# A change to a kernel

A Trainium2 kernel in raw Bass. Each change is traced through the code before it is run; then its result is given, and at the end why.

## The inputs

From the reference program:

~~~python
kernel_name = 'mk_cond_seq_d2_seqx_r2_6e005e'
~~~

The reference program's inputs, by name, type and shape:

~~~text
x: float32 [2, 2048, 512]
cond_1024: float32 [2, 512]
mask_BxSxSx11_ik0: int32 [2, 2048, 2048, 11]
L0_cond_Wq: float32 [512, 512]
L0_cond_bq: float32 [512]
L0_cond_Wk: float32 [512, 512]
L0_cond_bk: float32 [512]
L0_cond_Wv: float32 [512, 512]
L0_cond_bv: float32 [512]
L0_cond_Wo: float32 [512, 512]
L0_cond_bo: float32 [512]
L0_cond_Wln1: float32 [512, 1024]
L0_cond_bln1: float32 [1024]
L0_cond_Wln2: float32 [512, 1024]
L0_cond_bln2: float32 [1024]
L0_cond_W1: float32 [512, 2048]
L0_cond_b1: float32 [2048]
L0_cond_W2: float32 [2048, 512]
L0_cond_b2: float32 [512]
L1_cond_W_self: float32 [512, 1024]
L1_cond_b_self: float32 [512]
L1_cond_w_bias: float32 [11]
L1_cond_b_bias: float32 []
L1_cond_Wq: float32 [2, 512, 512]
L1_cond_bq: float32 [2, 512]
L1_cond_Wk: float32 [2, 512, 512]
L1_cond_bk: float32 [2, 512]
L1_cond_Wout: float32 [2, 16, 32, 512]
L1_cond_bout: float32 [2, 512]
~~~

## The kernel

This version passes the check below. Parts that the changes do not touch are left out, as marked.

~~~python
from contextlib import ExitStack
import numpy as np
import concourse.bass as bass
from concourse import mybir
F32 = mybir.dt.float32
F32R = mybir.dt.float32r
I32 = mybir.dt.int32
ALU = mybir.AluOpType
ACT = mybir.ActivationFunctionType
AX = mybir.AxisListType
B, S, D = 2, 2048, 512
H, HD = 16, 32
FF = 4 * D
NK = D // 128
# ... lines 15 to 18 left out
SCALE = 1.0 / float(np.sqrt(HD))
CH = 512
NCH = S // CH
NC8 = B * NCH
NF = FF // 128
NQ = NC8 * NF
NT = B * S // 128
NU = B * (H // 4) * NCH
NGRP = 16 * NU
# ... lines 28 to 51 stand in the diff
        self.uses = []
        for p in range(NGRP // 2):
            v, f = divmod(p, 8)
            if f == 6 and v + 1 < NU:
                self.use(("row", v + 1))
# ... lines 57 to 63 stand in the diff
        self.bank[what] = 3 + len(self.uses) % 4
        self.before[what] = self.uses[-4] if len(self.uses) > 3 else None
        self.uses.append(what)
class Front:
    def __init__(self, nc, sems, which, xin, hf, hp, shared):
        self.pe, self.act, self.dve, self.pool = nc.tensor, nc.scalar, nc.vector, nc.gpsimd
        self.which, self.xin, self.hf, self.hp = which, xin, hf, hp
        self.ps, self.ident, self.sc1, self.mhalf, self.bst, self.mv, self.ve, self.rstd, self.s_ssv, self.s_mh = shared
        self.first = NC8 * which
        (self.s_x, self.s_stats, self.s_aggr, self.s_var, self.s_rstd, self.s_norm, self.s_turn, self.s_hf, self.s_hi,
         self.s_lo) = sems
    def dve_stats(self, ci, ts):
        dve, c = self.dve, self.first + ci
# ... lines 77 to 83 left out
    def pool_rstd(self, ci):
        pool, s, c = self.pool, ci % 2, self.first + ci
        pool.wait_ge(self.s_aggr, NK * (c + 1))
        pool.tensor_scalar(self.ve[:, s, :], self.mv[:, s, :, 1], EPS, None, ALU.add).then_inc(self.s_var, 1)
# ... lines 88 to 90 left out
    def dve_scale(self, ci, ts):
        dve, s = self.dve, ci % 2
        dve.wait_ge(self.s_rstd, self.first + ci + 1)
# ... lines 94 to 96 left out
    def pe_turn(self, ci, k, bank):
        pe, c = self.pe, self.first + ci
# ... lines 99 to 106 left out
    def act_turn(self, ci, k, bank):
        act, q, w, b = self.act, NK * (self.first + ci) + k, self.which, ci // NCH
# ... lines 109 to 112 left out
        act.activation(self.hf[:, k % 2, :], self.ps[:, bank, :], ACT.Identity, bias=self.sc1[:, w, 1, k, b:b + 1],
                       scale=self.sc1[:, w, 0, k, b:b + 1]).then_inc(self.s_hf, 1)
    def dve_turn(self, ci, k):
        dve, q, hp, hf = self.dve, NK * (self.first + ci) + k, self.hp[ci % 2], self.hf[:, k % 2, :]
# ... lines 117 to 120 left out
def program(nc, a):
    pe, act, dve, pool, sp = nc.tensor, nc.scalar, nc.vector, nc.gpsimd, nc.sync
    qk_d = nc.dram_tensor("qk_d", [B, 4, D, S], F32, kind="Internal").ap()
    v_d = nc.dram_tensor("v_d", [4 * B, 128, S // 128, 128], F32, kind="Internal").ap()
    ao_d = nc.dram_tensor("ao_d", [NT, 128, D], F32, kind="Internal").ap()
    x2_d = nc.dram_tensor("x2_d", [B * S, D], F32, kind="Internal").ap()
    x3_d = nc.dram_tensor("x3_d", [B * S, D], F32, kind="Internal").ap()
# ... lines 128 to 133 left out
    with ExitStack() as ctx:
        cursor = [(nc.sbuf_base + 31) // 32 * 32]
        def sem(name):
            return ctx.enter_context(nc.semaphore(name))
        def place(name, shape, at, dt=F32):
            return nc.alloc_sbuf_tensor_at(name, list(shape), dt, offset=at)
        def take(name, shape, dt=F32):
            at = cursor[0]
            cursor[0] += (4 * int(np.prod(shape[1:])) + 31) // 32 * 32
            return place(name, shape, at, dt)
        ps = ctx.enter_context(nc.psum_tensor("ps", [128, 8, 512], F32))
# ... lines 145 to 152 left out
        s_ident, s_mh, s_ssp, s_ssv = sem("s_ident"), sem("s_mh"), sem("s_ssp"), sem("s_ssv")
        s_wln = [sem(f"s_wln{i}") for i in range(4)]
        s_sml = [sem(f"s_sml{i}") for i in range(2)]
        s_wh, s_wlo = sem("s_wh"), sem("s_wlo")
        fsems = [sem(n) for n in ("s_x", "s_stats", "s_aggr", "s_var", "s_rstd", "s_norm", "s_turn", "s_hf", "s_hi", "s_lo")]
        shared = (ps, ident, sc1, mhalf, bst, mv, ve, rstd, s_ssv, s_mh)
        ring = Ring()
        top = nc.sbuf_top // 32 * 32
        wln = place("wln", [128, 2, NK, 2 * D], top - 32768)
        ksb = [place("ks0", [128, 4, S], top - 32768, F32R), None]
        qsb = take("qs", [128, 3, 4, CH], F32R)
# ... lines 164 to 166 left out
        after_q = cursor[0]
# ... lines 168 to 171 left out
        hpa1 = take("hpa1", [128, 2, NK, CH], F32R)
        hpa0 = take("hpa0", [128, 2, NK, CH], F32R)
        fa = Front(nc, fsems, 0, take("xina", [128, NK, D]), take("hfa", [128, 2, CH]), [hpa0, hpa1], shared)
        wtmp = take("wtmpa", [128, 4, D])
        wqkv = [take("w" + n, [128, 2, NK, D], F32R) for n in "qkv"]
        st = take("st", [128, 8, CH], F32R)
        vst = take("vst", [128, 4, D])
        pad = take("pad", [128, CH])
        s_wt = [sem(f"s_wt{j}") for j in range(4)]
        s_bias = sem("s_bias")
        s_pad = sem("s_pad")
        s_kd = [sem(f"s_kd{i}") for i in range(2)]
        s_qd = [sem(f"s_qd{i}") for i in range(4)]
        s_md, s_mm, s_mr, s_nm, s_nt, s_nh = (sem(n) for n in ("s_md", "s_mm", "s_mr", "s_nm", "s_nt", "s_nh"))
        s_qst = [sem(f"s_qst{i}") for i in range(8)]
        s_vst = [sem(f"s_vst{i}") for i in range(4)]
# ... lines 188 to 206 stand in the diff
            sem(n) for n in ("s_sc", "s_exp", "s_pv", "s_add", "s_end", "s_accs", "s_accv", "s_rec", "s_an", "s_on",
                             "s_wo"))
        def sp_load_ss(i, ns):
            for n in ns:
                sp.dma_start(wln[:, i, :, 256 * n:256 * n + 256],
# ... lines 212 to 223 left out
        def dve_scale_shift(i, k, bank):
            dve.wait_ge(s_sml[i], 32 - 16 * i)
            dve.wait_ge(s_ssp, 2 * (NK * i + k + 1))
            for half in range(2):
                n = NK * half + k
                dve.tensor_scalar(sc1[:, i, half, k, :], ps[:, bank, 2 * n:2 * n + 2], bln[:, i, n:n + 1],
                                  1.0 - half, ALU.add, ALU.add).then_inc(s_ssv, 1)
        def pe_early(step):
# ... lines 232 to 238 left out
            v, n = divmod(u, 64)
            hq, kc = divmod(n, 4)
# ... lines 241 to 247 left out
            pe.matmul(ps[:, 6 + u % 2, :], qsb[0:96, v, hq // 4, 128 * (hq % 4):128 * (hq % 4) + 128],
                      ksb[0][0:96, hq // 4, CH * kc:CH * kc + CH], start=True, stop=True).then_inc(s_mm, 1)
        def dve_early(step):
            if step == 64:
                dve_row_max(0)
            elif step == 65:
                dve_row_split(0, 6)
            else:
                u = step - step // 64 * 2
                v, n = divmod(u, 64)
# ... lines 258 to 273 left out
        def sp_row(v):
            sp.wait_ge(s_nh, 2 * v + 2)
            sp.wait_ge(s_pad, 32)
            for r in range(2):
                sp.dma_start(qsb[96 + r:97 + r, v % 3, :, :].bitcast(F32), nmr[:, r, :].bitcast(F32)).then_inc(s_md, 16)
        def pe_bank_free(what):
            if ring.before[what] is None:
                if ring.bank[what] < 6:
                    pe.wait_ge(s_vev, 4 * NC8 - 5 + ring.bank[what])
                return
            kind, n = ring.before[what]
            if kind == "max":
                pe.wait_ge(s_mr, n + 1)
            elif kind == "row":
# ... lines 288 to 290 left out
        def pe_max(u):
            v, n = divmod(u, 64)
            w = v // NCH
            hq, kc = divmod(n, 4)
# ... lines 295 to 298 left out
            pe.matmul(ps[:, ring.bank["max", u], :], qsb[0:96, v % 3, hq // 4, 128 * (hq % 4):128 * (hq % 4) + 128],
                      ksb[w % 2][0:96, hq // 4, CH * kc:CH * kc + CH], start=True, stop=True).then_inc(s_mm, 1)
# ... lines 301 to 304 left out
        def dve_max(u):
            v, n = divmod(u, 64)
# ... lines 307 to 315 left out
        def load_q(eng, v):
            w, qc = divmod(v, NCH)
            b, f = w // 4, 128 * (w % 4)
            for r, part in enumerate((0, 0, 1)):
                eng.dma_start(qsb[32 * r:32 * r + 32, v % 3, :, :].bitcast(F32),
                             qk_d[b, part, f:f + 128, CH * qc:CH * qc + CH].rearrange("(h e) s -> e h s", e=HD)
                             ).then_inc(s_qd[v % 3], 16)
        def pe_out_free(nb):
            if nb < 4:
                return
            ci, r = divmod(nb - 4, 12)
# ... lines 327 to 330 left out
        def pe_qkv():
# ... lines 332 to 341 left out
            for ci in range(NC8):
# ... lines 343 to 346 left out
                for j in range(12):
                    nb = 12 * ci + j
                    bank = 2 + nb % 4
                    if 4 <= j < 8 and ci + 1 < NC8:
                        fa.pe_turn(ci + 1, j - 4, j % 2)
                    w = wqkv[j // 4]
                    if ci == 0 and j % 4 == 0:
                        pe.wait_ge(s_wlo, 4 * (j // 4) + 4)
# ... lines 355 to 374 left out
        def dve_split(n, lo, src, hi):
            dve.wait_ge(s_wh, n + 1)
            dve.tensor_tensor(lo, src, hi.bitcast(F32), ALU.subtract).then_inc(s_wlo, 1)
        def act_qkv():
# ... lines 379 to 384 left out
            for ci in range(NC8):
                for j in range(8):
                    if j >= 4 and ci + 1 < NC8:
# ... lines 388 to 396 left out
                    if ci == NCH and j in (3, 5, 7):
                        if j == 3:
                            for i in range(8):
                                act.wait_ge(s_qst[i], 128)
                            act.wait_ge(s_pad, 32)
                        load_k(act, 0, j // 2 - 1, 0)
                        load_k(act, 0, j // 2 - 1, 1)
                    if ci == NCH + 1 and j in (1, 3, 5):
                        load_q(act, j // 2)
        def dve_qkv():
# ... lines 407 to 423 left out
            for ci in range(NC8):
# ... lines 425 to 427 left out
                for j in range(12):
                    if j < 8 and ci + 1 < NC8:
                        if j < 2 and ci:
                            fa.dve_stats(ci + 1, (2 * j, 2 * j + 1))
                        elif 2 <= j < 4 and ci:
                            fa.dve_scale(ci + 1, (2 * j - 4, 2 * j - 3))
                        elif j >= 4:
# ... lines 435 to 442 left out
                    if j < 8:
# ... lines 444 to 449 left out
                        dve.scalar_tensor_tensor(
                            out=st[:, r1, :], in0=ps[:, bank, :], scalar=bqk[:, j // 4, j % 4:j % 4 + 1],
                            in1=st[:, r1 - 1, :].bitcast(F32), op0=ALU.add, op1=ALU.subtract).then_inc(s_ql, 1)
                    else:
                        t = j - 8
                        dve.wait_ge(s_vm, 4 * ci + t + 1)
                        if ci:
                            dve.wait_ge(s_vst[t], 16 * ci)
                        dve.tensor_tensor(vst[:, t, :], ps[:, bank, :], bvB[:, :], ALU.add).then_inc(s_vev, 1)
        def pool_qkv():
# ... lines 460 to 466 left out
            for ci in range(NC8 - 1):
                fa.pool_rstd(ci + 1)
                if ci == 1:
                    pool.wait_ge(s_ssv, 16)
                    pool.wait_ge(s_ssp, 16)
                    pool.dma_start(ksb[0][96:128, :, :].bitcast(F32).rearrange("p h (c n) -> p (h c) n", n=CH),
                                   pad[96:128, :].unsqueeze(1).to_broadcast([32, 16, CH])).then_inc(s_pad, 16)
                    pool.dma_start(qsb[96:128, :, :, :].bitcast(F32).rearrange("p s h n -> p (s h) n"),
                                   pad[96:128, :].unsqueeze(1).to_broadcast([32, 12, CH])).then_inc(s_pad, 16)
        def sp_load_x(ci):
            if ci:
# ... lines 478 to 485 stand in the diff
            sp.dma_start(bln[:, 0, :], a["bln1c"]).then_inc(s_sml[0], 16)
            sp_load_x(0)
            sp_load_ss(0, (0, 2))
            sp.dma_start(ident[:, :], a["c_ident"]).then_inc(s_ident, 16)
            sp_load_ss(0, (1, 3))
            sp.dma_start(bln[:, 1, :], a["bln2c"]).then_inc(s_sml[1], 16)
            for i, name in enumerate(("Wq", "Wk", "Wv")):
# ... lines 493 to 498 left out
                for k in range(NK):
                    if i:
                        sp.wait_ge(s_wlo, 4 * i + k - 3)
                    sp.dma_start(wtmp[:, k, :], ktiles(a[name])[:, k, :]).then_inc(s_wt[k], 16)
            sp_load_ss(1, (0, 2, 1, 3))
            for ci in range(NC8):
                b, c = divmod(ci, NCH)
                for j in range(12):
                    if ci == NC8 - 1 and j == 4:
                        for t in range(4):
# ... lines 509 to 515 stand in the diff
                        step += 3
                        if step - 3 <= 65 < step:
                            sp_row(0)
                    if j < 8:
                        u = 8 * ci + j
                        for x, done in ((0, s_qh), (1, s_ql)):
                            r = 2 * (u % 4) + x
                            sp.wait_ge(done, u + 1)
                            sp.dma_start(qk_d[b, 2 * (j // 4) + x, 128 * (j % 4):128 * (j % 4) + 128,
                                              CH * c:CH * c + CH], st[:, r, :].bitcast(F32)).then_inc(s_qst[r], 16)
                    else:
                        sp.wait_ge(s_vev, 4 * ci + j - 7)
                        sp.dma_start(v_d[4 * b:4 * b + 4, :, 4 * c + j - 8, :].rearrange("w p e -> p w e"),
                                     vst[:, j - 8, :].rearrange("p (w e) -> p w e", w=4)).then_inc(s_vst[j - 8], 16)
        def qkv_over(eng):
            eng.wait_ge(s_vm, 4 * NC8)
            eng.wait_ge(s_vev, 4 * NC8)
            eng.wait_ge(s_qh, 8 * NC8)
            for r in range(8):
                eng.wait_ge(s_qst[r], 32 * NC8)
            for t in range(4):
                eng.wait_ge(s_vst[t], 16 * NC8)
        last_max = 64 * NU - 1
        more = 64 * (NU - 1)
        def score_bank(n):
            return n % 3 if n < more else (1, 2, 0, ring.bank["max", last_max], ring.bank["row", NU - 1])[(n - more) % 5]
        def pe_scores(g, hh):
            v, kt = divmod(g, 16)
            w, n = v // NCH, 4 * g + hh
            if kt == 0 and hh == 0:
# ... lines 546 to 548 left out
                pe.wait_ge(s_pad, 48 if w else 32)
            if n >= more + 5:
                pe.wait_ge(s_exp, n - 4)
            elif n == more + 4:
                pe.wait_ge(s_nh, 2 * NU)
            elif n == more + 3:
                pe.wait_ge(s_mr, last_max + 1)
            elif n >= 3:
                pe.wait_ge(s_exp, n - 2)
            pe.matmul(ps[:, score_bank(n), :], ksb[w % 2][:, hh, 128 * kt:128 * kt + 128], qsb[:, v % 3, hh, :],
# ... lines 559 to 590 stand in the diff
            pe.wait_ge(s_vev, 4 * NC8 - 3)
            for p in range(NGRP // 2):
                v, f = divmod(p, 8)
                if f == 6 and v + 1 < NU:
                    pe_row(v + 1)
                for i in range(8):
                    u = EARLY - 2 + 8 * p + i
                    if u < 64 * NU:
                        pe_max(u)
                    pe_scores(2 * p + i // 4, i % 4)
# ... lines 601 to 633 stand in the diff
                act.wait_ge(s_an, v - 1)
            act.activation(accv[:, v % 2, :], ps[:, 7, :], ACT.Copy).then_inc(s_accv, 1)
        def act_attention():
            for p in range(NGRP // 2):
                v, f = divmod(p, 8)
# ... lines 639 to 642 left out
                if v == NU - 1 and f in (4, 5):
                    act_out_turn(f - 4)
            act_values(NU - 1)
        def dve_sums(v):
            dve.wait_ge(s_end, v + 1)
            if v >= 2:
                dve.wait_ge(s_ao, 16 * (v - 1))
            dve.tensor_copy(accs[:, v % 2, :], ps[:, ring.bank["sums", v], :]).then_inc(s_accs, 1)
        def dve_recip(v):
            dve.wait_ge(s_accs, v + 1)
            dve.reciprocal(accs[:, v % 2, :], accs[:, v % 2, :]).then_inc(s_rec, 1)
# ... lines 654 to 666 stand in the diff
            dve_split(12 + k, wo[:, 1, k, :], wtmpo[:, k, :], wo[:, 0, k, :])
        def dve_attention():
            for p in range(NGRP // 2):
                v, f = divmod(p, 8)
                if f == 6 and v + 1 < NU:
                    dve_row_split(v + 1, ring.bank["row", v + 1])
# ... lines 673 to 679 stand in the diff
                    if u < 64 * NU:
                        dve_max(u)
                        if u % 64 == 63:
                            dve_row_max(u // 64)
                if f == 0 and v >= 2:
                    dve_recip(v - 2)
                if f == 3 and v == NU - 1:
# ... lines 687 to 693 stand in the diff
        def pool_values(v):
            pool.wait_ge(s_rec, v + 1)
            pool.wait_ge(s_accv, v + 1)
            pool.tensor_tensor(accs[:, v % 2, :], accv[:, v % 2, :], accs[:, v % 2, :], ALU.mult).then_inc(s_an, 1)
        def pool_attention():
            pool.memset(ones[:, :], 1.0).then_inc(s_on, 1)
            qkv_over(pool)
            pool.wait_ge(s_pad, 32)
# ... lines 702 to 728 stand in the diff
        def sp_store_ao(v):
            w, qc = divmod(v, NCH)
            b, k = divmod(w, 4)
            t0 = 16 * b + 4 * qc
            sp.wait_ge(s_an, v + 1)
# ... lines 734 to 737 left out
        def sp_attention():
            qkv_over(sp)
            for p in range(NGRP // 2):
                v, f = divmod(p, 8)
                w, c = v // NCH + 1, v % NCH
                if f == 2 and v >= 1 and v + 2 < NU:
                    sp.wait_ge(s_sc, 64 * v + 16)
# ... lines 745 to 747 left out
                if f == 6 and v + 1 < NU:
                    sp_row(v + 1)
                if f == 6 and v == NU - 1:
                    sp_store_ao(v - 1)
                if v + NCH - c < NU and c < 2 and f in (1, 3, 4):
                    i = 3 * c + (1, 3, 4).index(f)
# ... lines 754 to 767 stand in the diff
                    for t in range(3):
                        sp_load_ao(t)
                    for t in range(2):
                        sp_load_residual(t)
        at1 = base
# ... lines 773 to 778 left out
        hfb = take("hfb", [128, 2, CH])
        hpb0 = take("hpb0", [128, 2, NK, CH], F32R)
        b1c = take("b1c", [128, NF])
        after_f = cursor[0]
        boB = place("boB", [128, D], chain_end - 10368)
        wtb = place("wtb", [128, 3, D], after_w - 16384)
# ... lines 785 to 787 left out
        aT = place("aT", [128, 2, 2, D], base + 16384, F32R)
        assert cursor[0] <= top - 16384
        cursor[0] = after_f
        hpb1 = take("hpb1", [128, 2, NK, CH], F32R)
        fb = Front(nc, fsems, 1, xinb, hfb, [hpb0, hpb1], shared)
        s_a3 = [sem(f"s_a3{i}") for i in range(3)]
        s_x3 = [sem(f"s_x3{i}") for i in range(5)]
        s_x2 = [sem(f"s_x2{i}") for i in range(5)]
        s_oh, s_ol, s_om, s_ob, s_oo = (sem(n) for n in ("s_oh", "s_ol", "s_om", "s_ob", "s_oo"))
        def ff_part(n):
            c0, k = divmod(n, 8)
# ... lines 799 to 802 left out
            if t >= 3:
                sp.wait_ge(s_ol, t - 2)
            if t % 4 == 0:
                sp.wait_ge(s_ao, 16 * (16 * (t // 16) + 13 + t % 16 // 4))
            sp.dma_start(ao[:, t % 3, :], ao_d[t]).then_inc(s_a3[t % 3], 16)
# ... lines 808 to 813 stand in the diff
            if k < 4:
                src = ktiles(a["W1"])[:, k, 512 * c0:512 * c0 + 512]
            else:
                src = ktiles(a["W2"])[:, 4 * c0 + k - 4, :]
            if n >= 8:
                if n >= 12:
                    sp.wait_ge(s_wlo, n + 13)
            elif n < 3:
                sp.wait_ge(s_end, NU)
            else:
                sp.wait_ge(s_wlo, n + 14)
# ... lines 825 to 838 left out
        def sp_load_x2(ci):
            sp.dma_start(fb.xin[:, :, :],
                         x2_d[CH * ci:CH * ci + CH, :].rearrange("(t p) d -> p t d", p=128)).then_inc(fb.s_x, 16)
        def sp_out():
            for t in range(NT):
# ... lines 844 to 859 left out
                elif t == 7:
                    sp_store_ao(NU - 1)
        def pe_out_tile(t):
            bank = (1, 2, 0)[t % 3]
            if t == 0:
                pe.wait_ge(s_wlo, 16)
            if 16 <= t < 20:
                if t == 16:
                    pe.wait_ge(s_accs, NU)
                    pe.wait_ge(s_accv, NU)
# ... lines 870 to 873 left out
            else:
                pe.wait_ge(s_exp, 64 * NU - 3 + t)
# ... lines 876 to 900 left out
        def dve_out():
            for t in range(NT):
                dve.wait_ge(s_om, t + 1)
                dve.wait_ge(s_ob, t + 1)
                dve.tensor_tensor(x2[:, t % 5, :], ps[:, (1, 2, 0)[t % 3], :], x2[:, t % 5, :], ALU.add).then_inc(s_oo, 1)
                if t == 0:
                    dve_sums(NU - 1)
                if t + 2 < NT:
                    dve_out_turn(t + 2)
                if t == 2:
                    dve_recip(NU - 1)
# ... lines 912 to 919 left out
        def pool_out():
            pool.wait_ge(s_bias, 64)
            for t in range(NT):
                if t == 6:
                    pool_values(NU - 1)
# ... lines 925 to 927 left out
                pool.tensor_tensor(x2[:, t % 5, :], x2[:, t % 5, :], boB[:, :], ALU.add).then_inc(s_ob, 1)
        def out_over(eng):
            eng.wait_ge(s_om, NT)
            eng.wait_ge(s_oo, NT)
            eng.wait_ge(s_wlo, 24)
            eng.wait_ge(s_bias, 80)
            eng.wait_ge(fb.s_lo, NK * (fb.first + 1))
# ... lines 935 to 937 left out
        g32 = take("g32", [128, 3, CH])
        gp = take("gp", [128, 2, 2, CH], F32R)
        res = take("res", [128, 4, D])
        wtf = take("wtf", [128, 4, D])
        s_f1, s_g, s_gh, s_gl, s_f2, s_rb, s_ro = (sem(n) for n in (
            "s_f1", "s_g", "s_gh", "s_gl", "s_f2", "s_rb", "s_ro"))
        s_rd, n_rd = s_qd, [3 * ((NU + 2 - i) // 3) for i in range(3)] + [0]
        s_rs, n_rs = s_vst, NC8
        def home(name, at):
            return place(name, [128, NK, 512], at)[:, :, :]
# ... lines 948 to 952 left out
        x40 = place("x40", [NB, D], nc.sbuf_top - 2048)
        spot, spots = [0], ((at2 + 65536, 28672), (at2 + 65536 + 69760, 9056))
        def early(name, *shape, dt=F32):
# ... lines 956 to 961 left out
            return place(name, shape, at, dt)[(slice(None),) * len(shape)]
# ... lines 963 to 974 left out
        gm_ = {(0, 0): place("gm00", [128, NK, 320], at2 + 16384), (1, 0): place("gm10", [128, NK, 320], at1 + 49152),
               (0, 1): place("gm01", [128, NK, 320], at1 + 54272), (1, 1): place("gm11", [128, NK, 320], at1 + 59392)}
        s_cw_wc, s_cw_wv, s_cw_k0, s_cw_q0, s_cw_k1, s_cw_q1, s_cw_nat, s_cw_o0 = s_qst
        n_cw = 32 * NC8 + 16
        s_cw_o1, s_small, s_x40 = sem("s_cw_o1"), sem("s_small"), sem("s_x40")
        (s_xT, s_xTc, s_nz, s_nzm, s_nzb, s_prep, s_qt, s_qtc, s_kvm, s_kv, s_rowm, s_rhi,
         s_rlo, s_khm, s_kh, s_gmm, s_gma, s_gmd, s_ggm, s_ggh, s_ggl, s_vwm, s_vw, s_wvh, s_wvl) = (
            sem(n) for n in ("s_xT", "s_xTc", "s_nz", "s_nzm", "s_nzb", "s_prep",
# ... lines 983 to 985 left out
        LAST = NC8 - 1
        def pe_ff1(q):
            ci, f = divmod(q, NF)
            hp, r = fb.hp[ci % 2], q % 2
            if f == 0:
                pe.wait_ge(fb.s_lo, NK * (fb.first + ci + 1))
            if ci == 0 and f % 4 == 0:
                pe.wait_ge(s_wlo, 20 + 2 * f)
# ... lines 994 to 1000 left out
        def pe_ff2(q):
            ci, f = divmod(q, NF)
            pe.wait_ge(s_gl, q + 1)
            if ci == 0 and f % 4 == 0:
                pe.wait_ge(s_wlo, 24 + 2 * f)
# ... lines 1006 to 1027 left out
        def pe_graph_start(f):
            if f == 1:
                pe.wait_ge(fb.s_lo, NK * (fb.first + NC8))
# ... lines 1031 to 1034 left out
            elif f == 2:
# ... lines 1036 to 1038 left out
            elif f == 6:
# ... lines 1040 to 1054 left out
            elif f in (7, 8):
# ... lines 1056 to 1064 left out
            elif f == 9:
                pe.wait_ge(s_rlo, 1)
                pe_kh(0, 7)
            elif f in (10, 11):
                for kin in (2 * f - 20, 2 * f - 19):
                    if kin == 0:
                        pe.wait_ge(s_rlo, 4)
                    elif kin == 1:
                        pe.wait_ge(s_kh, 2)
                    elif kin == 2:
# ... lines 1075 to 1078 left out
        def pe_ff():
            out_over(pe)
            pe_ff1(0)
            for q in range(NQ):
                ci, f = divmod(q, NF)
                if 8 <= f < 12 and ci + 1 < NC8:
# ... lines 1085 to 1098 left out
        def act_graph_start(f):
# ... lines 1100 to 1102 left out
            elif f in (7, 8):
                act_rows(f - 7, 14 - f, D)
            elif f in (10, 11):
                act_gm(0, 0, 2 * f - 19, 7, 2 * f - 18)
        def act_ff():
            out_over(act)
            act.wait_ge(s_bias, 96)
            for q in range(NQ + 1):
                if q > 1:
                    ci, f = divmod(q - 2, NF)
                    if ci == LAST:
                        act_graph_start(f)
                if q:
                    ci, f = divmod(q - 1, NF)
                    if 8 <= f < 12 and ci + 1 < NC8:
# ... lines 1118 to 1136 left out
        def dve_rows(i, b, bank, c0, w):
# ... lines 1138 to 1143 left out
            dve.scalar_tensor_tensor(out=rows[:, b, c0:c0 + w], in0=hi, scalar=sel[:, 0:1], in1=lo, op0=ALU.mult,
                                     op1=ALU.add).then_inc(s_rlo, 1)
        def dve_kh(d, bank):
            dve.wait_ge(s_khm, d + 1)
            dve.tensor_tensor(khT[:, d, :, :], ps[:, bank, 0:NK * NB].rearrange("p (k n) -> p k n", n=NB),
                              colb[:, 3 + d, :].unsqueeze(2).to_broadcast([128, NK, NB]), ALU.add).then_inc(s_kht, 1)
# ... lines 1150 to 1159 left out
        s_kht = sem("s_kht")
        def dve_graph_start(f):
            if f == 1:
                dve.wait_ge(s_x40, 32)
                dve.tensor_reduce(nz40[:, 0:1], x40[0:NB, :], AX.X, ALU.add).then_inc(s_nz, 1)
                dve.wait_ge(s_nz, 1)
                dve.tensor_scalar(nz40[:, 1:2], nz40[:, 0:1], 0.0, None, ALU.not_equal).then_inc(s_nz, 1)
            elif f == 2:
                dve.wait_ge(s_nzm, 1)
                dve.tensor_copy(nzb, ps[:, 7, 0:NB]).then_inc(s_nzb, 1)
            elif f == 6:
# ... lines 1171 to 1180 left out
                dve.tensor_tensor(kvt, kvt, colb[:, 0, :].unsqueeze(2).to_broadcast([128, NK, NB]),
                                  ALU.add).then_inc(s_kv, 1)
                dve.wait_ge(s_kv, 2)
                dve.wait_ge(s_kvm, 1)
                dve.tensor_tensor(kvT, kvt, ps[:, 6, 0:NK * NB].rearrange("p (k n) -> p k n", n=NB),
                                  ALU.add).then_inc(s_kv, 1)
            elif f in (7, 8):
                dve_rows(f - 7, f - 7, 14 - f, 0, D)
            elif f == 9:
                dve_kh(0, 7)
            elif f in (10, 11):
                dve_gm(0, 0, 2 * f - 20, 6, 2 * f - 19)
        def dve_ff():
            out_over(dve)
            dve_gelu(0)
            for q in range(NQ):
                ci, f = divmod(q, NF)
                if ci + 1 < NC8:
# ... lines 1199 to 1210 left out
                if f == NF - 1:
                    for t in range(4):
                        dve.wait_ge(s_f2, 4 * q + t + 1)
                        dve.wait_ge(s_rb, 4 * ci + t + 1)
                        dve.tensor_tensor(res[:, t, :], ps[:, t, :], res[:, t, :], ALU.add).then_inc(s_ro, 1)
                if ci == LAST:
                    dve_graph_start(f)
        def pool_graph_start(f):
# ... lines 1219 to 1223 left out
            elif f == 2:
# ... lines 1225 to 1229 left out
            elif f == 6:
# ... lines 1231 to 1243 left out
        def pool_ff():
            out_over(pool)
            pool.wait_ge(s_bias, 96)
            for ci in range(NC8):
                for t in range(4):
                    pool.wait_ge(s_rd[t], 16 * (n_rd[t] + ci + 1))
                    pool.tensor_tensor(res[:, t, :], res[:, t, :], b2B[:, :], ALU.add).then_inc(s_rb, 1)
                if ci + 1 < NC8:
                    fb.pool_rstd(ci + 1)
            pool.wait_ge(fb.s_lo, NK * (fb.first + NC8))
            for f in (1, 2, 6):
                pool_graph_start(f)
        def sp_graph_weights(f):
# ... lines 1257 to 1261 left out
            elif f == 7:
# ... lines 1263 to 1271 left out
        def sp_graph_start(f):
            if f == 0:
                sp.wait_ge(fb.s_lo, NK * (fb.first + NC8))
# ... lines 1275 to 1277 left out
                for b in range(B):
                    sp.dma_start(x40[NG * b:NG * b + NG, :], x3_d[S * b:S * b + NG, :]).then_inc(s_x40, 16)
# ... lines 1280 to 1289 left out
        def sp_ff():
# ... lines 1291 to 1294 left out
            for q in range(NQ):
# ... lines 1296 to 1305 left out
                if f == 2 and ci + 1 < NC8:
                    sp.wait_ge(fb.s_turn, NK * (fb.first + ci + 1))
# ... lines 1308 to 1316 left out
        def ff_over(eng):
            eng.wait_ge(s_f1, NQ)
            eng.wait_ge(s_f2, 4 * NQ)
            eng.wait_ge(s_ro, 4 * NC8)
# ... lines 1321 to 1447 left out
        (s_nz1, s_zs, s_nzv, s_tx, s_xh, s_xl, s_tz, s_zT, s_edge, s_score, s_self, s_af, s_mx, s_sub, s_ex, s_sm,
         s_rc, s_w, s_tw, s_wT, s_hd, s_out) = (
            sem(n) for n in ("s_nz1", "s_zs", "s_nzv", "s_tx", "s_xh", "s_xl", "s_tz", "s_zT", "s_edge", "s_score",
                             "s_self", "s_af", "s_mx", "s_sub", "s_ex", "s_sm", "s_rc", "s_w", "s_tw", "s_wT", "s_hd",
                             "s_out"))
        def weights_read(eng):
            eng.wait_ge(s_gmm, 16)
            for t in range(4):
                eng.wait_ge(s_rs[t], 16 * (n_rs + NC8))
# ... lines 1457 to 1574 left out
        def act_graph():
# ... lines 1576 to 1580 left out
            for t in range(-1, NT):
# ... lines 1582 to 1586 left out
                if t + 1 < NT:
# ... lines 1588 to 1590 left out
                    act.activation(ex[:, (t + 1) % 2, :], af[:, (t + 1) % 2, :], ACT.Exp).then_inc(s_ex, 1)
# ... lines 1592 to 1605 left out
        def dve_edges(t):
# ... lines 1607 to 1611 left out
            dve.tensor_reduce(deg[:, :], av, AX.X, ALU.add).then_inc(s_edge, 1)
# ... lines 1613 to 1616 left out
            dve.tensor_reduce(vb[:, :], awv, AX.X, ALU.add).then_inc(s_edge, 1)
# ... lines 1618 to 1620 left out
            dve.scalar_tensor_tensor(out=c2[:, t % 2, :], in0=vb[:, :], scalar=wbB[:, 11:12], in1=ms[:, :],
                                     op0=ALU.add, op1=ALU.add).then_inc(s_edge, 1)
        def groups(v):
            return v.rearrange("p (g m) -> p g m", m=NG)
        def dve_soft1(t):
# ... lines 1626 to 1631 left out
            for d in range(2):
                dve.tensor_tensor(a4[:, :, d, :], ps[:, 1 + d, 0:320].rearrange("p (h m) -> p h m", m=NG),
                                  c2[:, j, 20 * d:20 * d + 20].unsqueeze(1).to_broadcast([128, H, NG]),
                                  ALU.add).then_inc(s_af, 1)
# ... lines 1636 to 1639 left out
        def dve_soft2(t):
            j = t % 2
            dve.wait_ge(s_ex, t + 1)
            dve.tensor_reduce(sm[:, j, :], groups(ex[:, j, :]), AX.X, ALU.add).then_inc(s_sm, 1)
# ... lines 1644 to 1647 left out
        def dve_graph_out(t):
# ... lines 1649 to 1651 left out
            dve.scalar_tensor_tensor(out=ot[:, t % 3, :], in0=ps[:, 3 + t % 2, :], scalar=0.0, in1=xt[:, t % NX, :],
                                     op0=ALU.max, op1=ALU.add).then_inc(s_out, 1)
# ... lines 1654 to 1753 left out
~~~

## The check

Each version is built for the chip and then run in the instruction-level simulator with its race detector on. The run must end, and the outputs must be finite and agree with the reference within bounds. A version can fail by a data race, a semaphore race, a deadlock, NaN or inf, wrong values, a read of memory that it has not written, or a refusal by the build. The simulator fills memory that was never written with NaN and refuses most reads of bytes that still belong to an earlier tile.

## Change 1, to the kernel above

~~~diff
--- before.py
+++ after.py
@@ -28,24 +28,34 @@
 TRI = ((0, 0), (0, 1), (1, 0))
 HG = ((0, 3), (3, 3), (6, 3), (9, 3), (12, 2), (14, 2))
 EARLY = 84
-ADD_DMA = (1, 2, 4, 6, 8, 10, 12)
-ADD_POOL = (0, 3, 5, 7, 9, 11, 13, 14)
-ADD_PE = (15,)
-LAST_DMA = (1, 2, 5, 6, 10)
-LAST_DVE = (0, 3, 4, 7, 8, 9, 11, 12, 13, 14)
+ACCS = 3
+RING = 6
+ADD_DMA = ((3, 7, 11), (5, 9, 13))
+ADD_POOL = (4, 6, 8, 10, 12, 14, 15)
+LAST_DMA = ((5, 10), (6,))
+LAST_DVE = (3, 4, 7, 8, 9, 11, 12, 13, 14)
+LAST_PE = (15,)
 def with_maxima(ci, j):
     return ci > NCH + 1 or (ci == NCH + 1 and j >= 8)
 def max_count(v, n):
     return 64 * v + n + 1
-def dma_tiles(v):
-    return LAST_DMA if v == NU - 1 else ADD_DMA
+def dma_tiles(v, d):
+    return (LAST_DMA if v == NU - 1 else ADD_DMA)[d]
 def added_tiles(v):
     return LAST_DVE if v == NU - 1 else ADD_POOL
-def dma_count(v, kt):
-    j = dma_tiles(v).index(kt)
-    return 16 * ((len(ADD_DMA) + 1 - j % 2) // 2 * v + j // 2 + 1)
+def dma_count(v, d, kt):
+    return 16 * (len(ADD_DMA[d]) * v + dma_tiles(v, d).index(kt) + 1)
 def add_count(v, kt):
-    return (len(ADD_POOL) - 1) * v + max(added_tiles(v).index(kt), 1)
+    return (len(ADD_POOL) + 1) * v + added_tiles(v).index(kt) + 1
+def exp_slot(g):
+    v, kt = divmod(g, 16)
+    if kt < ACCS:
+        return (ACCS + RING) * (v % 2) + kt
+    return ACCS + ((16 - ACCS) * v + kt - ACCS) % RING
+def slot_before(g):
+    n = 16 - ACCS
+    i = n * (g // 16) + g % 16 - ACCS - RING
+    return 16 * (i // n) + i % n + ACCS if i >= 0 else None
 class Ring:
     def __init__(self):
         self.bank, self.before = {}, {}
@@ -57,7 +67,7 @@
             for i in range(8):
                 if EARLY - 2 + 8 * p + i < 64 * NU:
                     self.use(("max", EARLY - 2 + 8 * p + i))
-            if f == 0 and v:
+            if f == 2 and v:
                 self.use(("sums", v - 1))
         self.use(("sums", NU - 1))
     def use(self, what):
@@ -188,19 +198,17 @@
         s_qm, s_qh, s_ql, s_vm, s_vev = (sem(n) for n in ("s_qm", "s_qh", "s_ql", "s_vm", "s_vev"))
         cursor[0] = after_q
         ksb[1] = take("ks1", [128, 4, S], F32R)
-        vq = take("vq", [128, 2, S // 128, 128])
-        pt = take("pt", [128, 8, 4, CH])
-        accd = take("accd", [128, 2, 4, CH])
-        pacc = take("pacc", [128, 4, CH])
+        vq = take("vq", [128, S // 128, 128])
+        pt = take("pt", [128, 2 * ACCS + RING, 4, CH])
         cursor[0] += 2048
         accv = take("accv", [128, 2, CH])
         accs = take("accs", [128, 2, CH])
         ones = take("ones", [128, 32])
         chain_end = cursor[0]
         assert chain_end <= top - 32768
-        wtmpo = place("wtmpo", [128, NK, D], after_q + 32768)
+        wtmpo = place("wtmpo", [128, NK, D], top - 24576)
         wo = place("wo", [128, 2, NK, D], top - 16384, F32R)
-        s_vq = [sem(f"s_vq{i}") for i in range(2)]
+        s_vq = [sem(f"s_vq{i}") for i in range(4)]
         s_ao = sem("s_ao")
         s_dma = [sem(f"s_dma{i}") for i in range(2)]
         (s_sc, s_exp, s_pv, s_add, s_end, s_accs, s_accv, s_rec, s_an, s_on, s_wo) = (
@@ -478,8 +486,8 @@
                 sp.wait_ge(fa.s_turn, NK * ci)
             sp.dma_start(fa.xin[:, :, :],
                          x_d[CH * ci:CH * ci + CH, :].rearrange("(t p) d -> p t d", p=128)).then_inc(fa.s_x, 16)
-        def sp_load_v(w):
-            sp.dma_start(vq[:, w % 2, :, :], v_d[w]).then_inc(s_vq[w % 2], 16)
+        def sp_load_v(w, i):
+            sp.dma_start(vq[:, 4 * i:4 * i + 4, :], v_d[w][:, 4 * i:4 * i + 4, :]).then_inc(s_vq[i], 16)
         def sp_qkv():
             step = 0
             sp.dma_start(condT[:, :, :], a["condT"].rearrange("(k p) b -> p k b", p=128)).then_inc(s_sml[0], 16)
@@ -509,7 +517,8 @@
                             sp.wait_ge(s_vst[t], 16 * NCH)
                         sp.wait_ge(s_vm, 4 * (NC8 - 1))
                         sp.wait_ge(fa.s_turn, NK * NC8)
-                        sp_load_v(0)
+                        for i in range(4):
+                            sp_load_v(0, i)
                     if j == 8 and ci + 2 < NC8:
                         sp_load_x(ci + 2)
                     if with_maxima(ci, j):
@@ -559,32 +568,35 @@
                       start=True, stop=True).then_inc(s_sc, 1)
         def pe_values(g):
             v, kt = divmod(g, 16)
-            w = v // NCH
             pe.wait_ge(s_exp, 4 * g + 4)
-            if kt == 0:
-                pe.wait_ge(s_vq[w % 2], 16 * (w // 2 + 1))
-                if v:
-                    pe.wait_ge(s_accv, v)
+            if kt % 4 == 0:
+                pe.wait_ge(s_vq[kt // 4], 16 * (v // NCH + 1))
+            if kt == 0 and v:
+                pe.wait_ge(s_accv, v)
             for hh in range(4):
-                m = pe.matmul(ps[32 * hh:32 * hh + 32, 7, :], vq[:, w % 2, kt, 32 * hh:32 * hh + 32],
-                              pt[:, g % 8, hh, :], start=(kt == 0), stop=(kt == 15))
+                m = pe.matmul(ps[32 * hh:32 * hh + 32, 7, :], vq[:, kt, 32 * hh:32 * hh + 32],
+                              pt[:, exp_slot(g), hh, :], start=(kt == 0), stop=(kt == 15))
             m.then_inc(s_pv, 1)
         def pe_ones(bank, src, start, stop):
             for hh in range(4):
                 m = pe.matmul(ps[32 * hh:32 * hh + 32, bank, :], ones[:, :], src[:, hh, :], start=start, stop=stop)
             return m
+        def accumulator(v, i):
+            return pt[:, exp_slot(16 * v + i), :, :]
         def pe_sums(v):
             bank = ring.bank["sums", v]
+            last = v == NU - 1
             pe_bank_free(("sums", v))
             pe.wait_ge(s_on, 1)
-            for kt in ADD_PE:
-                pe_ones(bank, pt[:, (16 * v + kt) % 8, :, :], kt == ADD_PE[0], False)
-            pe.wait_ge(s_dma[1], dma_count(v, dma_tiles(v)[-2]))
-            pe_ones(bank, accd[:, 1, :, :], False, False)
-            pe.wait_ge(s_add, add_count(v, added_tiles(v)[-1]))
-            pe_ones(bank, pacc[:, :, :], False, False)
-            pe.wait_ge(s_dma[0], dma_count(v, dma_tiles(v)[-1]))
-            pe_ones(bank, accd[:, 0, :, :], False, True).then_inc(s_end, 1)
+            if last:
+                for kt in LAST_PE:
+                    pe_ones(bank, pt[:, exp_slot(16 * v + kt), :, :], kt == LAST_PE[0], False)
+                pe.wait_ge(s_dma[1], dma_count(v, 1, dma_tiles(v, 1)[-1]))
+                pe_ones(bank, accumulator(v, 2), False, False)
+            pe.wait_ge(s_dma[0], dma_count(v, 0, dma_tiles(v, 0)[-1]))
+            pe_ones(bank, accumulator(v, 1), not last, False)
+            pe.wait_ge(s_add, add_count(v, added_tiles(v)[-1]) + (0 if last else 1))
+            pe_ones(bank, accumulator(v, 0), False, True).then_inc(s_end, 1)
         def pe_attention():
             pe.wait_ge(s_mr, EARLY - 2)
             pe.wait_ge(fa.s_hf, NK * NC8)
@@ -601,33 +613,41 @@
                 if p:
                     pe_values(2 * p - 2)
                     pe_values(2 * p - 1)
-                if f == 0 and v:
+                if f == 2 and v:
                     pe_sums(v - 1)
             pe_out_tile(0)
             pe_values(NGRP - 2)
             pe_values(NGRP - 1)
             pe_sums(NU - 1)
         def act_exp(g, hh):
+            v, kt = divmod(g, 16)
             n = 4 * g + hh
             act.wait_ge(s_sc, n + 1)
             if hh == 0 and g == 0:
                 act.wait_ge(s_qm, 8 * NC8)
                 act.wait_ge(s_wlo, 12)
-            if hh == 0 and g == 4:
+            if hh == 0 and g == 5:
                 act.wait_ge(s_vm, 4 * NC8)
-            if hh == 0 and g == 6:
+            if hh == 0 and g == 7:
                 for i in range(8):
                     act.wait_ge(s_qst[i], 32 * NC8)
-            if g >= 8 and hh == 0:
-                ev, ekt = divmod(g - 8, 16)
-                act.wait_ge(s_pv, g - 7)
-                if ekt in dma_tiles(ev):
-                    act.wait_ge(s_dma[dma_tiles(ev).index(ekt) % 2], dma_count(ev, ekt))
-                elif ekt in added_tiles(ev):
+            if hh == 0 and g == 16:
+                for t in range(4):
+                    act.wait_ge(s_vst[t], 16 * NC8)
+                act.wait_ge(s_pad, 32)
+            if hh == 0 and kt < ACCS:
+                if v >= 2:
+                    act.wait_ge(s_end, v - 1)
+            elif hh == 0 and slot_before(g) is not None:
+                before = slot_before(g)
+                ev, ekt = divmod(before, 16)
+                act.wait_ge(s_pv, before + 1)
+                if ekt in added_tiles(ev):
                     act.wait_ge(s_add, add_count(ev, ekt))
                 else:
-                    act.wait_ge(s_end, ev + 1)
-            act.activation(pt[:, g % 8, hh, :], ps[:, score_bank(n), :], ACT.Exp, scale=SCALE).then_inc(s_exp, 1)
+                    d = 0 if ekt in dma_tiles(ev, 0) else 1
+                    act.wait_ge(s_dma[d], dma_count(ev, d, ekt))
+            act.activation(pt[:, exp_slot(g), hh, :], ps[:, score_bank(n), :], ACT.Exp, scale=SCALE).then_inc(s_exp, 1)
         def act_values(v):
             act.wait_ge(s_pv, 16 * v + 16)
             if v >= 2:
@@ -654,13 +674,11 @@
         def dve_add(kt):
             v = NU - 1
             dve.wait_ge(s_exp, 4 * (16 * v + kt) + 4)
-            if kt == LAST_DVE[1]:
-                dve.wait_ge(s_end, v)
-                first = pt[:, (16 * v + LAST_DVE[0]) % 8, :, :]
-            else:
-                dve.wait_ge(s_add, add_count(v, kt) - 1)
-                first = pacc[:, :, :]
-            dve.tensor_tensor(pacc[:, :, :], first, pt[:, (16 * v + kt) % 8, :, :], ALU.add).then_inc(s_add, 1)
+            if kt == LAST_DVE[0]:
+                dve.wait_ge(s_pv, 16 * v + 1)
+            dve.wait_ge(s_add, add_count(v, kt) - 1)
+            dve.tensor_tensor(accumulator(v, 0), accumulator(v, 0), pt[:, exp_slot(16 * v + kt), :, :],
+                              ALU.add).then_inc(s_add, 1)
         def dve_split_wo(k):
             dve.wait_ge(s_wo, 16)
             dve.tensor_copy(wo[:, 0, k, :], wtmpo[:, k, :]).then_inc(s_wh, 1)
@@ -673,7 +691,7 @@
                 if v == NU - 1 and f in (0, 2):
                     dve_split_wo(f)
                     dve_split_wo(f + 1)
-                if f == 1 and v:
+                if f == 3 and v:
                     dve_sums(v - 1)
                 for i in range(8):
                     u = EARLY - 2 + 8 * p + i
@@ -687,7 +705,7 @@
                     dve_recip(v - 1)
                 if v == NU - 1:
                     for kt in (2 * f, 2 * f + 1):
-                        if kt in LAST_DVE[1:]:
+                        if kt in LAST_DVE:
                             dve_add(kt)
                     if f in (5, 6):
                         dve_out_turn(f - 5)
@@ -702,27 +720,28 @@
             pool.dma_start(ksb[1][96:128, :, :].bitcast(F32), ksb[0][96:128, :, :].bitcast(F32)).then_inc(s_pad, 16)
             for g in range(NGRP):
                 v, kt = divmod(g, 16)
-                if kt in dma_tiles(v):
-                    j = dma_tiles(v).index(kt)
+                for d in range(2):
+                    if kt in dma_tiles(v, d):
+                        pool.wait_ge(s_exp, 4 * g + 4)
+                        if kt == dma_tiles(v, d)[0]:
+                            pool.wait_ge(s_pv, 16 * v + 2 + d)
+                        else:
+                            pool.wait_ge(s_dma[d], dma_count(v, d, kt) - 16)
+                        pool.dma_start(accumulator(v, 1 + d), pt[:, exp_slot(g), :, :],
+                                       accum_op=ALU.add).then_inc(s_dma[d], 16)
+                if v < NU - 1 and kt in ADD_POOL:
                     pool.wait_ge(s_exp, 4 * g + 4)
-                    if j >= 2:
-                        pool.wait_ge(s_dma[j % 2], dma_count(v, kt) - 16)
-                        pool.dma_start(accd[:, j % 2, :, :], pt[:, g % 8, :, :], accum_op=ALU.add).then_inc(s_dma[j % 2], 16)
-                    else:
-                        if v:
-                            pool.wait_ge(s_end, v)
-                        pool.dma_start(accd[:, j % 2, :, :], pt[:, g % 8, :, :]).then_inc(s_dma[j % 2], 16)
-                elif v < NU - 1 and kt in ADD_POOL[1:]:
-                    pool.wait_ge(s_exp, 4 * g + 4)
-                    if kt == ADD_POOL[1]:
-                        if v:
-                            pool.wait_ge(s_end, v)
-                        first = pt[:, (16 * v + ADD_POOL[0]) % 8, :, :]
+                    if kt == ADD_POOL[0]:
+                        pool.wait_ge(s_pv, 16 * v + 1)
                     else:
                         pool.wait_ge(s_add, add_count(v, kt) - 1)
-                        first = pacc[:, :, :]
-                    pool.tensor_tensor(pacc[:, :, :], first, pt[:, g % 8, :, :], ALU.add).then_inc(s_add, 1)
-                if kt == 2 and v >= 2:
+                    pool.tensor_tensor(accumulator(v, 0), accumulator(v, 0), pt[:, exp_slot(g), :, :],
+                                       ALU.add).then_inc(s_add, 1)
+                if v < NU - 1 and kt == 15:
+                    pool.wait_ge(s_dma[1], dma_count(v, 1, dma_tiles(v, 1)[-1]))
+                    pool.wait_ge(s_add, add_count(v, 15))
+                    pool.tensor_tensor(accumulator(v, 0), accumulator(v, 0), accumulator(v, 2), ALU.add).then_inc(s_add, 1)
+                if kt == 3 and v >= 2:
                     pool_values(v - 2)
                 if kt == 10 and v == NU - 1:
                     pool_values(v - 1)
@@ -754,14 +773,14 @@
                     sp.wait_ge(s_pad, 48)
                     sp.wait_ge(s_sc, 64 * v + 8 * f)
                     load_k(sp, w, i // 2, i % 2)
-                if v + NCH - c < NU and (c, f) == (2, 4):
-                    sp.wait_ge(s_sc, 64 * v + 8 * f)
-                    if w >= 2:
-                        sp.wait_ge(s_pv, 64 * (w - 1))
-                    sp_load_v(w)
+                if v + 1 < NU and c == NCH - 1 and f in (3, 5, 7):
+                    sp.wait_ge(s_pv, 2 * p - 2)
+                    sp_load_v(w, (f - 3) // 2)
+                if v and c == 0 and f == 1:
+                    sp.wait_ge(s_pv, 16 * v)
+                    sp_load_v(w - 1, 3)
                 if f == 4 and v == NU - NCH:
                     sp.wait_ge(s_sc, 64 * v)
-                    sp.wait_ge(s_pv, 16 * v)
                     sp.dma_start(wtmpo[:, :, :], ktiles(a["Wo"])).then_inc(s_wo, 16)
                 if f == 2 and v == NU - 1:
                     sp.dma_start(boB[:, :], row("bo")).then_inc(s_bias, 16)
@@ -808,6 +827,8 @@
         def sp_load_residual(t):
             if t >= 5:
                 sp.wait_ge(s_x2[t % 5], 16 * (t // 5))
+            elif t == 2:
+                sp.wait_ge(s_wlo, 16)
             sp.dma_start(x2[:, t % 5, :], x_d[128 * t:128 * t + 128, :]).then_inc(s_x3[t % 5], 16)
         def sp_ff_weights(n):
             c0, k = divmod(n, 8)
~~~

### Trace

1. The diff in order.
   - Constants: `ACCS = 3`, `RING = 6`, new tile lists, `dma_count`, `add_count`, `exp_slot`, `slot_before`.
   - `Ring`: sums use moves to `f == 2`.
   - Buffers: `vq` is halved, `pt` has 12 slots, `accd` and `pacc` go, `wtmpo` moves to `top - 24576`, `s_vq` has 4 semaphores.
   - `sp_load_v` works in quarters, four at the start.
   - `pe_values`, `pe_sums`, `dve_add` and the `act_exp` guards change; `dve_sums` moves.
   - Pool accumulates in place in `pt`, on `s_dma[0]`, `s_dma[1]` and `s_add`.
   - SP loads `vq` quarters, the `wtmpo` load loses a wait, and residual `t == 2` waits on `s_wlo`.

2. Space. Old: 16384 + 65536 + 16384 + 8192 = 106496 bytes. New: 8192 + 12*8192 = 106496. `chain_end` is unchanged.

3. Coverage. Tiles 0, 1, 2 are accumulators. DMA takes 3, 5, 7, 9, 11, 13 and Pool takes 4, 6, 8, 10, 12, 14, 15, so 3..15 appear once each. For v = 31: 5, 10 / 6 / 3, 4, 7, 8, 9, 11..14 / 15, again once each. `s_add` rises 7 + 1 = 8 per v, matching `len(ADD_POOL) + 1`. At v = 31 `dve_add(3)` waits for 248, the final add of v = 30.

4. First writes over the QKV buffers. Counted from `after_q`, `wv` is at 88192..104576, `st` at 104576..120960, `vst` to 129152 and `pad` to 131200. `pt` slot s is at 40960 + 8192s. Slot 5 (81920) touches `wv`, and g = 5 waits on `s_vm`. Slot 7 (98304) touches `st`, and g = 7 waits on `s_qst`. Slot 9 (114688) is first written at g = 16, which waits on `s_vst` and `s_pad`. The old guards at 4 and 6 land on the same addresses, so the offsets agree.

5. Ring slots. g = 9 reuses kt 3 of v = 0. g = 19 has i = 7, so it reuses (0, 10). g = 20 reuses (0, 11). Each waits `s_pv` at `before + 1` and the add or DMA count of that tile. Accumulator slots for v >= 2 wait `s_end` at v - 1, and `pe_sums(v - 2)` waited for `s_dma[0]` and the final `s_add`, which itself follows `s_dma[1]`. No data race is found here.

6. Is the first in-place add ahead of the value matmul's read? kt 3 waits `s_pv` at 16v + 2 (tile 1), kt 5 waits 16v + 3 (tile 2) and kt 4 waits 16v + 1 (tile 0). Closed.

7. `vq` quarters. At v = 3, f = 3, p = 27, SP waits `s_pv` 52, so tiles 0..3 of v = 3 have been read. f = 5 waits 56 and f = 7 waits 60. At v = 4, f = 1 it waits 64 for quarter 3. PE waits `s_vq[kt // 4]` at 32 for w = 1. Each quarter's next load follows a read that waited for the previous one. At v = 28..31 no load beyond w = 7 is issued. Closed.

8. Deadlock. PE at p has issued values to 2p - 1, while exp of g needs values of g - 6 at the nearest, issued already. `pe_sums(v - 1)` at f = 2 needs Pool's kt 15 work of v - 1, which depends on exps and value matmuls issued earlier. DVE takes the sums at f = 3 before its maxima, and the ring bank is wanted again at the fourth use after. Pool's `pool_values(v - 2)` needs `dve_recip` at f = 0. No cycle.

9. `wtmpo` at `top - 24576` lies in `ksb[0]`. w = 7 uses `ksb[1]`, and `s_sc` at 64*28 closes the reads of w = 6. The places of `ao` and `x2` are in omitted lines, so whether residual slots 0 and 1, loaded at v = 31, f = 2 without the `s_wlo` wait, touch it cannot be settled.

10. Semaphore `s_dma[1]`: who orders one v's last DMA before the next v's first? At kt 15 Pool runs `pool.wait_ge(s_dma[1], dma_count(v, 1, ...))`, so (v, 13) has completed before (v + 1, 5) is issued. Closed.

11. Semaphore `s_dma[0]`: the same question. For v = 0, tile 11 brings it to `16 * (0 + 2 + 1)` = 48. Tile 3 of v = 1 is g = 19. It is `dma_tiles(v, d)[0]`, so Pool takes the branch `pool.wait_ge(s_pv, 16 * v + 2 + d)` = 18 with `s_exp` at 80, and does not wait for 48. The old code waited `s_end` at v here, which covered both chains; that wait is gone.

12. Does another path order them? Exp of g = 19 waits on (0, 10), an `s_add` tile. The first ACT wait for 48 is exp of g = 20, after the exp Pool needs. `s_pv` 18 comes from PE at p = 9, while `pe_sums(0)`, which waits `s_dma[0]` 48, runs at p = 10. Pool's own waits in between are `s_exp`, `s_add` and `s_dma[1]` only. No printed semaphore wait says 48 was reached before the DMA of g = 19 is issued.

13. Who waits in that window? `act_exp(20, 0)` waits `s_dma[0]` at 48, and `pe_sums(0)` waits for 48. The DMA of g = 19 also adds 16 to it. The Trainium skill's DMA page says that with two DMAs in flight on one semaphore, the later one's early engine completions can fill the count for the earlier one. Here 48 can be made of increments from both tile 11 and tile 3.

14. Does the wait on `s_dma[1]` for (0, 13) order it indirectly? The same page describes the increment as a strongly ordered write per SDMA engine, and SWDGE posts on all 16, so on silicon (0, 13) complete may imply (0, 11) complete. It also says that two DMAs on the same queue are not ordered and that the author's ordering is the completion semaphore. A detector that goes by waits sees no edge. The kernel's habit of one semaphore per slot (`s_qst`, `s_vst`, `s_x2`) fits a checker that treats DMAs as independent.

15. Weighing. Data accesses, counts, space and slot reuse close. What stays open is `s_dma[0]` across the v boundaries where tile 3 comes first, starting at v = 0 to 1 and present on every schedule that the waits permit. The indirect queue ordering leaves some chance that the detector accepts it. The forecast is a semaphore race on `s_dma[0]`.

Verdict before the run: it fails with a semaphore race (chance of passing: 38 in 100).

### Result

The version passed the check.

## Why change 1 passed

A near version failed with a semaphore race:

~~~text
SemaphoreRace: DVE (I-32112) increments semaphore 167:s_add from 248 to 249 and is not ordered after Pool (I-36016)'s wait for it >= 245, which can be met by Pool (I-36010) (incremented it to 245) and also by this update: on hardware the wait may pass after either.
~~~

From that version to this one:

~~~diff
--- before.py
+++ after.py
@@ -677,6 +677,5 @@
             if kt == LAST_DVE[0]:
                 dve.wait_ge(s_pv, 16 * v + 1)
-            else:
-                dve.wait_ge(s_add, add_count(v, kt) - 1)
+            dve.wait_ge(s_add, add_count(v, kt) - 1)
             dve.tensor_tensor(accumulator(v, 0), accumulator(v, 0), pt[:, exp_slot(16 * v + kt), :, :],
                               ALU.add).then_inc(s_add, 1)
~~~

The shared count most at risk is `s_add`, which passes from Pool to DVE at the last v. Pool's adds for v = 30 end at 247 with tile 15 and at 248 with the add of `accumulator(v, 2)`. DVE's first add is tile 3 of v = 31. There `dve.wait_ge(s_add, add_count(v, kt) - 1)` waits for 8 * 31 + 0 + 1 - 1 = 248, so all of Pool's waits and increments come first.

The near version skipped this wait for `LAST_DVE[0]` and kept only those on `s_exp` and `s_pv`. Its message shows DVE going from 248 to 249 unordered after Pool's wait for 245, which is the wait of tile 14 (add count 246, less 1). The rule behind the message: an increment that a wait did not count, and by which it can also be met, must be ordered after that wait or after the increments that the wait counted.

On `s_dma[0]`, the next v's tile 3 has no direct wait for tile 11. Pool does wait for tile 13's full `s_dma[1]` count. The Trainium skill's DMA page says that SWDGE posts on all 16 engines and that each increment lands after all earlier writes of its engine, so tile 11's increments have landed too. That the checker credits this path is likely; the result names no path.

On a chip. No chip run of this version is shown, and a pass in the simulator leaves that open.

The trace in hindsight. Step 14 went wrong, and step 15 rested on it. It set down the closing argument, then dropped it for "A detector that goes by waits sees no edge", an assumption with no line behind it. The page's warning that two DMAs on one queue are unordered concerns data writes. The increment is the strongly ordered write.

Tiles 11 and 13 are both issued by Pool over 128 partitions, and at kt 15 Pool waits `s_dma[1]` for tile 13 before it issues the next v's tile 3. Those printed lines, with the page's rule, put tile 11's increments before tile 3's DMA. So the last sentence of step 13 is false as well: tile 11 is no longer in flight when tile 3 is issued, and 48 is made without tile 3's increments. Step 12 is true of direct waits only.

Step 3 has the 248 that matters, but treats it as a count check. It never asks what that wait orders at the change from Pool to DVE, which is where the near version broke. The sizes, slots and counts in steps 2, 3 and 5 to 7 recount correctly.

To carry over. When a change moves a running semaphore count from one engine to another, check that the new engine's first increment is ordered after each wait, on any engine, that does not count it, or after the increments that this wait counted. For Pool DMAs on all 16 engines that add 16 each, count a later DMA's full completion as covering the earlier one's increments.
